# A change to a kernel

A Trainium2 kernel in raw Bass. Each change is traced through the code before it is run; then its result is given, and at the end why.

## The inputs

From the reference program:

~~~python
kernel_name = 'mk_adaln_ffn_d2_seqx_r4_6dad5e'
~~~

The reference program's inputs, by name, type and shape:

~~~text
x: float32 [8, 256, 1024]
itok_B_0_7: int32 [8]
itok_B_0_23: int32 [8]
L0_cond_W: float32 [1024, 1024]
L0_cond_Wr: float32 [8, 1024]
L0_cond_A: float32 [8, 16, 1024]
L0_cond_B: float32 [8, 1024, 16]
L0_ffn_route_w: float32 [8, 1024]
L0_ffn_A: float32 [8, 16, 1024]
L0_ffn_Bw: float32 [8, 1024, 16]
L1_cond_W: float32 [1024, 1024]
L1_cond_b: float32 [1024]
L1_cond_lora_As: float32 [32, 1024, 16]
L1_cond_lora_Bs: float32 [32, 16, 1024]
L1_ffn_W_base: float32 [1024, 1024]
L1_ffn_b_base: float32 [1024]
L1_ffn_W_router: float32 [8, 1024]
L1_ffn_A: float32 [8, 16, 1024]
L1_ffn_B: float32 [8, 1024, 16]
~~~

## The kernel

This version passes the check below. Parts that the changes do not touch are left out, as marked.

~~~python
from contextlib import ExitStack
import concourse.bass as bass
from concourse import mybir
P = 128
F32 = mybir.dt.float32
F32R = mybir.dt.float32r
U32 = mybir.dt.uint32
I32 = mybir.dt.int32
ALU = mybir.AluOpType
ACT = mybir.ActivationFunctionType
NB, TPB, K, E, R, D = 8, 2, 8, 8, 16, 1024
ER = E * R
RC = E + ER
MC = RC + D
ZC = R + RC
DW = 256
SW = (R + MC - DW) // 2
KH = K // 2
Y_OF = [(0, DW - ZC), (DW - ZC, SW), (DW - ZC + SW, SW)]
CHUNKS = [(0, DW - R), (DW - R, SW), (DW - R + SW, SW)]
def adaln_ffn(nc, xT, lang_ids, slot_ids, W0, R0, A0, B0, Bw, W1, b1, lora_As, lora_Bs, F0, F1, F2, b_base, B1, out):
    C0C = ER + E + RC
# ... lines 23 to 27 left out
    with ctx:
        def sb(name, shape, dt=F32, where=None):
            return (where or ctx).enter_context(nc.sbuf_tensor(name, shape, dt))
        def twin(name, shape, where=None):
            with ExitStack() as landing:
                raw = sb(f"{name}_raw", shape, where=landing)
            return sb(name, shape, F32R, where), raw
        def sem(name):
            return ctx.enter_context(nc.semaphore(name))
        C0hi = sb("C0hi", [P, K, C0C], F32R)
        C0lo, C0raw = twin("C0lo", [P, K, C0C])
        with ExitStack() as adapters:
# ... lines 40 to 48 stand in the diff
            ws_hi.append(sb("ws_hi1", [P, D], F32R, fold))
            ws.append(twin("ws_lo1", [P, D], fold))
        ws_lo = [t for t, _ in ws]
        ybuf = [sb(f"ybuf{i}", [P, D]) for i in range(2)]
        x_raw0 = sb("x_raw0", [P, 2 * D])
        ident = sb("ident", [P, P])
        iota = sb("iota", [P, E])
        ids = sb("ids", [1, 2 * NB], I32)
        lang = sb("lang", [P, NB], I32)
# ... lines 58 to 64 stand in the diff
        whThi, whTlo = sb("whThi", [P, 2 * P], F32R), sb("whTlo", [P, 2 * P], F32R)
        wzThi, wzTlo = sb("wzThi", [P, P], F32R), sb("wzTlo", [P, P], F32R)
        x_raw1 = sb("x_raw1", [P, 2 * D])
# ... lines 68 to 72 left out
        G0, G1, GT = gate_tiles("c"), gate_tiles("f"), gate_tiles("t")
        w1raw = x_raw1[:, D:2 * D]
        G, G_raw = [], []
        def right_factors(p):
            with ExitStack() as raw:
                G_raw.append(sb(f"G_raw{p}", [P, 7, 2, SW], where=raw))
            G.append(sb(f"G{p}", [P, 7, 2, SW], F32R))
        right_factors(0)
        Mdir = sb("Mdir", [P, 2, K, DW], F32R)
# ... lines 82 to 88 stand in the diff
        slot_u = [sb(f"left{i}", [P, 2, KH * P], F32R) for i in range(3)]
        hsT = [sb(f"hsT{i}", [96, P], F32R) for i in range(2)]
        with ExitStack() as first:
            R0T, R0raw = twin("R0T", [P, K, 2 * RC], first)
            R0Thi, R0Tlo, R0raw = R0T[:, :, 0:RC], R0T[:, :, RC:2 * RC], R0raw[:, :, RC:2 * RC]
            bs_hi_t, (bs_lo_t, bs_place) = sb("bs_hi_t", [P, D], F32R, first), twin("bs_lo_t", [P, D], first)
            with ExitStack() as landing:
                bs_raw = sb("bs_raw", [P, D], where=landing)
# ... lines 97 to 103 stand in the diff
            for c in (1, 2, 0):
                Wb_of[c] = [sb(f"WbThi{c}", [P, K, CHUNKS[c][1]], F32R, second),
                            *twin(f"WbTlo{c}", [P, K, CHUNKS[c][1]], second)]
# ... lines 107 to 116 stand in the diff
        banks = ctx.enter_context(nc.psum_tensor("banks", [P, 8, 512], F32))
        p0, pt = banks[:, 3, :], banks[:, 4, :]
# ... lines 119 to 124 stand in the diff
        memsets_done = sem("memsets_done")
# ... lines 126 to 137 left out
        c0_used = sem("c0_used")
        c0_half, c0_sum, c0_hi, c0_lo = sem("c0_half"), sem("c0_sum"), sem("c0_hi"), sem("c0_lo")
        d0w_done, d0w_hi, d0w_lo = sem("d0w_done"), sem("d0w_hi"), sem("d0w_lo")
# ... lines 141 to 146 stand in the diff
        g_hi, g_lo, m_kept = sem("g_hi"), sem("g_lo"), sem("m_kept")
        g2_raw, g2_hi, g2_lo = sem("g2_raw"), sem("g2_hi"), sem("g2_lo")
        g3_raw, g3_hi, g3_lo = sem("g3_raw"), sem("g3_hi"), sem("g3_lo")
        x_in = [sem(f"x_in{i}") for i in range(2)]
        e_in, f_in, as_in = sem("e_in"), sem("f_in"), sem("as_in")
        as_hi, as_lo = sem("as_hi"), sem("as_lo")
        xT_hi, xT_lo = sem("xT_hi"), sem("xT_lo")
        p0_done, h1_done = sem("p0_done"), sem("h1_done")
        g0_step, g1_step, top_step = sem("g0_step"), sem("g1_step"), sem("top_step")
        lg0_ready, lg1_ready, lgt_ready = (sem(n) for n in ("lg0_ready", "lg1_ready", "lgt_ready"))
        maxt_ready = sem("maxt_ready")
# ... lines 158 to 163 stand in the diff
        m_ident, x2_in = sem("m_ident"), [sem(f"x2_in{i}") for i in range(2)]
# ... lines 165 to 170 left out
        lora_done, y_act, y_dve = sem("lora_done"), sem("y_act"), sem("y_dve")
        y_out = [sem(f"y_out{i}") for i in range(2)]
        block = ctx.enter_context(nc.Block())
        def rows(t, k):
            return t[:, k * P:(k + 1) * P]
# ... lines 176 to 200 left out
        def direct(which, row):
            return Mdir[:, which, row, R:DW]
        def m_lo_at(s, step):
            return 7 * (s // 2) + 3 * (s % 2) + step if s < 4 else 11 + s
# ... lines 205 to 210 stand in the diff
        C0_BANKS = [3, 5, 3, 5]
        d0w = banks[:, 7, 0:2 * RC]
# ... lines 213 to 240 left out
        A_ORDER = [("A11", 0, 0, 2), ("A21", 1, 0, 4), ("A12", 0, 1, 5), ("A22", 1, 1, 3)]
# ... lines 242 to 247 left out
        def wait_earlier(eng, s, n):
            if not isinstance(n, int) or n > 0:
                eng.wait_ge(s, n)
        @block.sync
        def _(sp):
# ... lines 253 to 262 left out
            def load_w0(j):
                load(W0_HOME[j][2][:, :], W0[j], w0_in[j])
# ... lines 265 to 291 left out
            def store_fe(c):
                s = slice(CHUNKS[c][0], CHUNKS[c][0] + CHUNKS[c][1])
                sp.wait_ge(fe_hi, c + 1)
                sp.wait_ge(fe_lo, c + 1)
                sp.dma_start(fe_hi_dram[0:P, s], fe_keep[0][:, s].bitcast(F32)).then_inc(fe_stored, 16)
                sp.dma_start(fe_lo_dram[0:P, s], fe_keep[1][:, s].bitcast(F32)).then_inc(fe_stored, 16)
# ... lines 298 to 312 stand in the diff
            sp.wait_ge(w1_hi, 1)
            sp.wait_ge(w1_lo, 1)
            load_w1(3)
            sp.wait_ge(acc_step, 1)
# ... lines 317 to 320 left out
                load_w1(s)
# ... lines 322 to 331 stand in the diff
                if guard:
                    sp.wait_ge(as_hi, b)
                    sp.wait_ge(as_lo, b)
                sp.dma_start(asraw[:, :, :], src).then_inc(as_in, 16)
# ... lines 336 to 344 left out
            sp.dma_start(fe_hi_dram[P:P + 1, :], b_acc[0:1, :]).then_inc(fe_stored, 16)
            sp.dma_start(fe_lo_dram[P:P + 1, :], b_acc[32:33, :]).then_inc(fe_stored, 16)
            sp.wait_ge(fe_stored, 128)
# ... lines 348 to 360 stand in the diff
                    sp.dma_start(outf[bass.ds(m * P + half * P, P), :], ybuf[half][:, :]).then_inc(y_out[half], 16)
# ... lines 362 to 372 left out
                if not last:
                    sp.wait_ge(lora_done, b * 6 + 6)
# ... lines 375 to 387 left out
                sp.dma_start(rows_of[1][:, early:D], ybuf[1][:, early:D]).then_inc(y_out[1], 16)
                sp.wait_ge(y_dve, b * 3 + 3)
                sp.dma_start(rows_of[0][:, early:D], ybuf[0][:, early:D]).then_inc(y_out[0], 16)
# ... lines 391 to 402 left out
        def _(gp):
            gp.memset(ident[:, :], 0.0).then_inc(gp_step, 1)
            gp.wait_ge(gp_step, 1)
            gp.affine_select(out=ident[:, :], in_=ident[:, :], compare_op=ALU.not_equal, fill=1.0,
# ... lines 407 to 413 stand in the diff
            gp.dma_start(lang[:, :], lang_ids.rearrange("(a b) -> a b", a=1).broadcast_to([P, NB])).then_inc(lang_in, 16)
            gp.wait_ge(fe_stored, 96)
            gp.memset(b_acc[:, :], 0.0).then_inc(acc_step, 1)
            def sub(out_, a, b):
                return gp.tensor_tensor(out_, a, b, ALU.subtract)
            def xT_lo_part(t, half, raw):
                for h in range(2):
                    gp.wait_ge(xT_hi, t * 2 + h - 1)
                    sub(half_of(xs[1], h), raw_block(raw, half, h), half_of(xs[0], h).bitcast(F32)).then_inc(xT_lo, 1)
            def s_lo_part(q, turn, n):
                left = left_of(turn)[("S3", "S4")[n]]
                gp.wait_ge(s_hi, q * 4 + 3 + n)
                sub(left[:, 1, :], raw_block(x_raw[turn], 1, n), left[:, 0, :].bitcast(F32)).then_inc(s34_lo, 1)
            xT_lo_part(2, 0, x_raw[1])
            gp.wait_ge(m_kept, 4)
            gp.wait_ge(m_done, m_count(K - 1, 1))
# ... lines 430 to 432 left out
            gp.wait_ge(g2_raw, 1)
            sub(right_raw(2, T2), r22, right_raw(2, T1)).then_inc(g2_raw, 1)
            gp.wait_ge(g2_raw, 3)
# ... lines 436 to 457 left out
        def _(act):
            def hi_half(done, nth, dst, src, ready):
                act.wait_ge(done, nth)
                act.activation(dst, src, ACT.Copy).then_inc(ready, 1)
# ... lines 462 to 465 left out
            def w0_split(j):
                hi, _, raw = W0_HOME[j]
# ... lines 468 to 472 left out
            def c0_half_part(g):
                hi_half(c0_used, 2 * g + 2, c0_sum_of(g), c0_pair(g, 1), c0_half)
            def c0_part(g):
                hi_half(c0_sum, g + 1, C0hi[:, 2 * g:2 * g + 2, ER + E:C0C], c0_sum_of(g), c0_hi)
            def xT_part(t, half, raw, landed, nth):
                if not isinstance(t, int) or t > 2:
                    act.wait_ge(p0_done, t)
                act.wait_ge(landed, nth)
                for h in range(2):
                    act.activation(half_of(xs[0], h), raw_block(raw, half, h), ACT.Copy).then_inc(xT_hi, 1)
            def exp0(t):
                act.wait_ge(max0_ready, t + 1)
                act.activation(G0["ex"][:, :], G0["mx"][:, 0:1], ACT.Exp, bias=G0["mx"][:, 1:2], scale=-1.0)\
                   .then_inc(exp0_ready, 1)
            def exp1(t):
                act.wait_ge(max1_ready, t + 1)
                act.activation(G1["ex"][:, :], G1["mx"][:, 0:1], ACT.Exp, bias=G1["mx"][:, 1:2], scale=-1.0)\
                   .then_inc(exp1_ready, 1)
# ... lines 491 to 496 stand in the diff
            def a_part(q, turn, nth):
                name, i, j, free = A_ORDER[nth]
                wait_earlier(act, p_done, q * 7 - 7 + free if not isinstance(q, int) or q > 0 else 0)
                hi_half(x1_sum, q * 4 + (2 if nth < 2 else 4), left_of(turn)[name][:, 0, :],
                        raw_block(x_raw[turn], i, j), a_hi)
            def s_part(q, turn, nth):
                name = ("S1", "S2", "S3", "S4")[nth]
                if nth < 2:
                    wait_earlier(act, p_done, q * 7 - 1 + nth if not isinstance(q, int) or q > 0 else 0)
                elif nth == 2:
                    act.wait_ge(h1_done, q * 2 + 2)
                else:
                    act.wait_ge(p_done, q * 7 + 1)
                j = (1, 1, 0, 1)[nth]
                hi_half(s_raw, q * 4 + (1, 3, 2, 4)[nth], left_of(turn)[name][:, 0, :], raw_block(x_raw[turn], 1, j), s_hi)
# ... lines 512 to 516 left out
            def y_direct(b, half, nth=None):
                act.wait_ge(lora_done, b * 6 + (nth or 3 * half + 1))
# ... lines 519 to 536 left out
            def keep_fe(c):
                c0, n = CHUNKS[c]
                act.wait_ge(fe_done, c + 1)
                act.activation(fe_keep[0][:, c0:c0 + n], m_psum(0, c), ACT.Copy, scale=2.0).then_inc(fe_hi, 1)
            def keep(out_, src, ready):
                act.activation(out_, src, ACT.Copy).then_inc(ready, 1)
# ... lines 543 to 579 left out
            act.activation(D0hi[:, :], D0raw[:, :], ACT.Copy, scale=2.0).then_inc(d0w_hi, 1)
            w0_split(3)
            c0_half_part(0)
# ... lines 583 to 591 stand in the diff
            x_first(0)
            c0_half_part(2)
# ... lines 594 to 601 left out
            for s in range(2, LAST):
                par, row, p = s % 2, M_ROWS[s], s // 2
                if s == 3:
# ... lines 605 to 610 stand in the diff
                w1_split(s + 2)
                act.wait_ge(m_ident, s + 1)
                keep(direct(0, row), m_psum(par, 0), m_hi)
# ... lines 614 to 621 left out
                else:
                    keep(right(p, B21)[0], m_psum(par, 1), m_hi)
                    keep(right(p, B22)[0], m_psum(par, 2), m_hi)
                    for nth, which in enumerate((T3, T2, T4)):
                        act.wait_ge(m_lo, m_lo_at(s, 2 + nth))
                        keep(right(p, which)[0], right_raw(p, which), g_hi)
            for s in (LAST, K - 1):
# ... lines 629 to 641 stand in the diff
            act.wait_ge(m_ident, LAST + 1)
            keep(right(3, B11)[0], m_psum(0, 1), g3_hi)
            a_part(0, 0, 2)
            for nth, which in ((1, T1), (2, T3), (3, T2), (4, T4)):
                act.wait_ge(g2_raw, nth)
                keep(right(2, which)[0], right_raw(2, which), g2_hi)
            act.wait_ge(m_done, m_count(LAST, 2))
            act.wait_ge(g2_lo, 7)
# ... lines 650 to 682 stand in the diff
# ... lines 683 to 688 left out
                if has_a:
                    exp0(a + 1)
# ... lines 691 to 696 stand in the diff
# ... lines 697 to 715 left out
        def _(dve):
            def lo(out_, src, hi, scale=1.0):
                return dve.scalar_tensor_tensor(out=out_, in0=src, scalar=scale, in1=hi.bitcast(F32),
                                                op0=ALU.mult, op1=ALU.subtract)
# ... lines 720 to 726 left out
            def w0_split(j):
                hi, low, raw = W0_HOME[j]
# ... lines 729 to 740 left out
            def c0_add(g):
                dve.wait_ge(c0_half, g + 1)
                dve.tensor_tensor(c0_sum_of(g), c0_pair(g, 0), c0_sum_of(g), ALU.add).then_inc(c0_sum, 1)
# ... lines 744 to 758 left out
            def spread(out_, h, g):
                return dve.tensor_tensor(out_.rearrange("p (e r) -> p e r", e=E), h.rearrange("p (e r) -> p e r", e=E),
                                         g[:, :].unsqueeze(2).broadcast_to([P, E, R]), ALU.mult)
            def gates0(t, b, meanwhile=None):
                dve.wait_ge(p0_done, t + 1)
                dve.tensor_tensor(G0["lg"][:, :], p0[:, ER:ER + E], bias[:, bass.ds(b * E, E)], ALU.add).then_inc(lg0_ready, 1)
                iota_there()
                dve.wait_ge(lg0_ready, t + 1)
                gates_from(G0, G0["lg"][:, :], t, g0_step, max0_ready, exp0_ready, meanwhile)
                wait_earlier(dve, thg_done, t)
                spread(hg[:, :], p0[:, 0:ER], G0["g"]).then_inc(hg_ready, 1)
            def gates_from(G, logits, t, step, max_ready, exp_ready, meanwhile=None):
# ... lines 771 to 781 left out
                dve.tensor_scalar(G["den"][:, :], G["ex"][:, :], 1.0, None, ALU.add).then_inc(step, 1)
# ... lines 783 to 792 left out
                dve.tensor_tensor(G["g"][:, :], G["ga"][:, :], G["gb"][:, :], ALU.add).then_inc(step, 1)
                at(8)
            def gates1(t, half, meanwhile):
                dve.wait_ge(z1_done, t + 1)
                dve.tensor_copy(G1["lg"][:, :], zd[half][:, R:R + E]).then_inc(lg1_ready, 1)
                iota_there()
                dve.wait_ge(lg1_ready, t + 1)
# ... lines 800 to 818 stand in the diff
                dve.tensor_scalar(GT["g"][:, :], iota[:, :], GT["ixf"][:, 0:1], GT["mx"][:, 0:1],
# ... lines 820 to 826 stand in the diff
            def whT_part(t, half):
                dve.wait_ge(whT_hi, t + 1)
                s = slice(half * P, (half + 1) * P)
                lo(whTlo[:, s], pt_wh, whThi[:, s]).then_inc(whT_lo, 1)
            def wzT_part(t):
                dve.wait_ge(wzT_hi, t + 1)
                lo(wzTlo[:, :], pt_wz, wzThi[:, :]).then_inc(wzT_lo, 1)
            def x1_add(q, g, raw, bank):
                dve.wait_ge(x1w_done, q * 4 + g + 1)
                dve.tensor_tensor(raw_quarter(raw, g), by_half(bank), raw_quarter(raw, g), ALU.add).then_inc(x1_sum, 1)
            def a_part(q, turn, nth, place=None):
                name, i, j, _ = A_ORDER[nth]
                left = left_of(turn)[name]
                dve.wait_ge(a_hi, q * 4 + (nth if place is None else place) + 1)
                lo(left[:, 1, :], raw_block(x_raw[turn], i, j), left[:, 0, :]).then_inc(a_lo, 1)
            def s_part(q, turn, nth):
                left = left_of(turn)[("S1", "S2")[nth]]
                dve.wait_ge(s_hi, q * 4 + nth + 1)
                lo(left[:, 1, :], raw_block(x_raw[turn], 1, 1), left[:, 0, :]).then_inc(s12_lo, 1)
            def s_sums(q, turn, nths):
                raw = x_raw[turn]
                A11r, A12r, A21r, A22r = (raw_block(raw, i, j) for i in range(2) for j in range(2))
                for nth in nths:
                    if nth == 0:
                        dve.wait_ge(a_lo, q * 4 + 4)
                        dve.tensor_tensor(A22r, A21r, A22r, ALU.add).then_inc(s_raw, 1)
                    elif nth == 1:
                        dve.tensor_tensor(A21r, A11r, A21r, ALU.subtract).then_inc(s_raw, 1)
                    elif nth == 2:
                        dve.wait_ge(s12_lo, q * 2 + 1)
                        dve.tensor_tensor(A22r, A22r, A11r, ALU.subtract).then_inc(s_raw, 1)
                    else:
                        dve.wait_ge(s12_lo, q * 2 + 2)
                        dve.tensor_tensor(A22r, A12r, A22r, ALU.subtract).then_inc(s_raw, 1)
# ... lines 861 to 875 left out
            def keep_p167(b):
                dve.wait_ge(p_done, b * 7 + 6)
                add_y(1, 1, cb, p1_of(), c_kept)
# ... lines 879 to 927 left out
            def lo_right(p, which, src, ready=None):
                hi, low = right(p, which)
                ins = lo(low, src, hi)
# ... lines 931 to 982 left out
            dve.tensor_tensor(D0raw[:, :], d0w[:, 0:RC], D0raw[:, :], ALU.add).then_inc(d0w_sum, 1)
            dve.wait_ge(d0w_hi, 1)
            lo(D0lo[:, :], D0raw[:, :], D0hi[:, :], 2.0).then_inc(d0w_lo, 1)
            w0_split(3)
            c0_add(0)
# ... lines 988 to 1000 stand in the diff
# ... lines 1001 to 1012 left out
            gates0(1, 0)
# ... lines 1014 to 1020 stand in the diff
            for g in range(2):
                x1_add(0, g, x_raw0, X1W_FIRST[g])
# ... lines 1023 to 1041 stand in the diff
            dve.wait_ge(g3_hi, 1)
            lo_right(3, B11, m_psum(0, 1), g3_lo)
            a_part(0, 0, 2, 1)
            for nth, which in enumerate((T1, T3, T2, T4)):
                dve.wait_ge(g2_hi, nth + 4)
                dve.wait_ge(g2_raw, 3 if nth < 2 else 4)
# ... lines 1048 to 1053 stand in the diff
            dve.wait_ge(g3_hi, 3)
# ... lines 1055 to 1058 left out
            dve.wait_ge(g3_hi, 4)
# ... lines 1060 to 1069 stand in the diff
                    lo_right(3, which, right_raw(3, which), g3_lo)
# ... lines 1071 to 1081 stand in the diff
                    y_c22(b - 1)
                hs_part(m + 1, 1)
                if has_a:
# ... lines 1085 to 1100 left out
                if has_a:
# ... lines 1102 to 1117 stand in the diff
                    a_part(q, 1 - turn, 2)
                    a_part(q, 1 - turn, 3)
                if has_a:
# ... lines 1121 to 1135 left out
        def _(pe):
            def three(out_, l, r, start, stop, **kw):
                pe.matmul(out_, l[0], r[0], start=start, stop=False, **kw)
                pe.matmul(out_, l[0], r[1], start=False, stop=False, **kw)
                return pe.matmul(out_, l[1], r[0], start=False, stop=stop, **kw)
            def with_both(out_, l, r, start, stop):
                n = out_.shape[-1] // 2
                pe.matmul(out_, l[0], r, start=start, stop=False, skip_group_check=True)
                return pe.matmul(out_[:, 0:n], l[1], r[:, 0:n], start=False, stop=stop, skip_group_check=True)
            def small0(t, left, landed):
                pe.wait_ge(xT_lo, landed)
                for k in range(K):
                    ins = three(p0[:, 0:C0C], left(k), (C0hi[:, k, :], C0lo[:, k, :]),
                                k == 0, k == K - 1, skip_group_check=True)
                ins.then_inc(p0_done, 1)
            def turn_small(s, nth, dst, src, done):
                pe.wait_ge(s, nth)
# ... lines 1153 to 1160 stand in the diff
                                (whThi[:, :], whTlo[:, :]), n == 0, n == 1, skip_group_check=True)
# ... lines 1162 to 1167 stand in the diff
                                (Wb_of[c][0][:, k, :], Wb_of[c][1][:, k, :]), k == 0, k == K - 1)
                if k1 == K:
                    ins.then_inc(m_done, 1)
# ... lines 1171 to 1195 left out
            for c in range(3):
                if c == 1:
                    pe.wait_ge(m_lo, m_lo_at(0, 3))
                for k in range(K):
                    ins = three(m_psum(0, c), split_of(bs_hi_t, bs_lo_t, k),
# ... lines 1201 to 1205 left out
            for j in range(K):
                ins = with_both(d0w, split_of(b0hi, b0lo, j), R0T[:, j, :], j == 0, j == K - 1)
            ins.then_inc(d0w_done, 1)
            for k in range(K):
# ... lines 1210 to 1212 left out
                for j in range(K):
                    ins = with_both(banks[:, C0_BANKS[k // 2] + k % 2, 0:2 * RC], split_of(W0_HOME[k][0], W0_HOME[k][1], j),
# ... lines 1215 to 1236 left out
            for s in range(4, LAST):
# ... lines 1238 to 1242 left out
                if s == 5:
                    for g in range(2, 4):
                        pe.wait_ge(x1_sum, g - 1)
# ... lines 1246 to 1254 left out
            for s in (LAST, K - 1):
                pe.wait_ge(w1_lo, s - 1)
                pe.wait_ge(m_lo, m_lo_at(s - 2, 1))
# ... lines 1258 to 1281 stand in the diff
                PRODUCTS = [("A11", B11, ca, True), ("S2", T2, cb, True), ("A22", T4, ce, True), ("S1", T1, cd, True),
# ... lines 1283 to 1287 left out
                def before(i):
                    if i == 0:
                        wait_earlier(pe, y_act, b * 3 - 1 if not first else 0)
                    elif i == 1:
                        pe.wait_ge(s12_lo, b * 2 + 2)
                        wait_earlier(pe, y_dve, b * 3 if not first else 0)
                        if first:
                            pe.wait_ge(g3_lo, 3)
                    elif i == 2:
                        wait_earlier(pe, y_dve, b * 3 - 1 if not first else 0)
                    elif i == 3:
                        wait_earlier(pe, y_dve, b * 3 - 2 if not first else 0)
# ... lines 1300 to 1307 left out
                def main_to(until):
                    for step in range(done[0], until):
                        if step < 2 * K:
# ... lines 1311 to 1321 left out
                            ins = three(zd[half][:, :], (rows(left[name][:, 0, :], k % KH), rows(left[name][:, 1, :], k % KH)),
                                        (Mdir[:, 0, k, :], Mdir[:, 1, k, :]), k == 0, k == K - 1, skip_group_check=True)
                            if k == K - 1:
                                ins.then_inc(h1_done, 1)
                        else:
# ... lines 1327 to 1335 left out
                            ins = three(bank, (rows(left[name][:, 0, :], k), rows(left[name][:, 1, :], k)),
                                        right(k, which), fresh and k == 0, k == KH - 1, skip_group_check=True)
                            if k == KH - 1:
                                ins.then_inc(p_done, 1)
                        done[0] = step + 1
# ... lines 1341 to 1368 stand in the diff
                adapter(m, 0)
                turn_hs(m + 1)
                main_to(21 + late)
# ... lines 1372 to 1388 left out
                pe.wait_ge(f_in, b * 48 + 48 + 32)
# ... lines 1390 to 1404 left out
                if has_a:
                    pe.wait_ge(whT_lo, a + 2)
                    for g in range(4):
                        if g == 1:
                            pe.wait_ge(y_act, b * 3 + 1)
                        elif g > 1:
# ... lines 1411 to 1418 stand in the diff
                pe.wait_ge(c_kept, b * 3 + 3)
                lora(m + 1, 1, 2)
                if not has_a:
# ... lines 1422 to 1433 left out
def kernel(**inputs):
# ... lines 1435 to 1464 left out
    for name, t in laid.items():
        a = _np.ascontiguousarray(t)
        arrays[f"in_{name}_dram"] = a
        args.append(nc.dram_tensor(f"in_{name}_dram", a.shape, _mybir.dt.from_np(a.dtype), kind="ExternalInput").ap())
# ... lines 1469 to 1472 left out
~~~

## The check

Each version is built for the chip and then run in the instruction-level simulator with its race detector on. The run must end, and the outputs must be finite and agree with the reference within bounds. A version can fail by a data race, a semaphore race, a deadlock, NaN or inf, wrong values, a read of memory that it has not written, or a refusal by the build. The simulator fills memory that was never written with NaN and refuses most reads of bytes that still belong to an earlier tile.

## Change 1, to the kernel above

~~~diff
--- before.py
+++ after.py
@@ -40,9 +40,10 @@
             b0hi, (b0lo, b0raw) = sb("b0hi", [P, D], F32R, adapters), twin("b0lo", [P, D], adapters)
         BwThi = sb("BwThi", [P, D], F32R)
         BwTlo, BwTraw = twin("BwTlo", [P, D])
-        D0hi = sb("D0hi", [P, RC], F32R)
-        D0lo, D0raw = twin("D0lo", [P, RC])
-        Ebuf = sb("Ebuf", [96, RC], F32R)
+        D0T, D0Traw = twin("D0T", [P, 2 * RC])
+        D0hi, D0lo, D0raw = D0T[:, 0:RC], D0T[:, RC:2 * RC], D0Traw[:, RC:2 * RC]
+        z_sum = sb("z_sum", [P, RC])
+        Ebuf = sb("Ebuf", [96, DW - R], F32R)
         asraw = sb("asraw", [P, K, R])
         ws_hi, ws = [sb("ws_hi0", [P, D], F32R)], [twin("ws_lo0", [P, D])]
         with ExitStack() as fold:
@@ -58,7 +59,7 @@
         langf = sb("langf", [P, NB])
         bias = sb("bias", [P, NB * E])
         bcol = sb("bcol", [P, K])
-        ones = sb("ones", [P, P])
+        ones = sb("ones", [P, P], F32R)
         hs = sb("hs", [P, 96], F32R)
         hg, wh, wz = sb("hg", [P, ER]), sb("wh", [P, ER]), sb("wz", [P, ER])
         hgThi, hgTlo = sb("hgThi", [P, P], F32R), sb("hgTlo", [P, P], F32R)
@@ -82,7 +83,7 @@
         with ExitStack() as fe:
             fe_keep = [sb("fe_keep_hi", [P, MC], F32R, fe), sb("fe_keep_lo", [P, MC], F32R, fe)]
         with ExitStack() as fold:
-            b_acc = sb("b_acc", [P, MC], where=fold)
+            b_lo, b_acc = twin("b_lo", [P, MC], fold)
             with ExitStack() as second_tile:
                 xT_second = [sb("xT_second_hi", [P, D], F32R, second_tile), *twin("xT_second_lo", [P, D], second_tile)]
             m_raw = sb("m_raw", [P, 4, SW], where=fold)
@@ -97,7 +98,7 @@
             w0s_hi, w0s = sb("w0s_hi", [P, D], F32R, first), twin("w0s_lo", [P, D], first)
         right_factors(1)
         w0_own, w0_ws, w0_bs = (w0s_hi, *w0s), [(ws_hi[i], *ws[i]) for i in range(2)], (bs_hi_t, bs_lo_t, bs_place)
-        W0_HOME = [w0_own, w0_ws[0], w0_ws[1], w0_bs, (b0hi, b0lo, b0raw), w0_own, xT_second, w0_ws[1]]
+        W0_HOME = [w0_own, w0_ws[0], w0_ws[1], w0_bs, (b0hi, b0lo, b0raw), w0_own, w0_ws[1], xT_second]
         xT_first = [w0_bs, xT_second]
         with ExitStack() as second:
             Wb_of = [None, None, None]
@@ -107,10 +108,13 @@
         B1Thi, (B1Tlo, B1raw) = ws_hi[0], ws[0]
         right_factors(2)
         right_factors(3)
-        Fbuf = sb("Fbuf", [96, D], F32R)
+        Fbuf = sb("Fbuf", [96, 2 * SW], F32R)
         slot_late = sb("left3", [P, 2, KH * P], F32R)
         xs = [sb("xThi", [P, D], F32R), sb("xTlo", [P, D], F32R)]
-        slot_early = [sb(f"left{i}", [P, 2, KH * P], F32R) for i in (4, 5)]
+        slot_early = [sb("left4", [P, 2, KH * P], F32R)]
+        with ExitStack() as late:
+            b_hi = sb("b_hi", [P, 2, 400], F32R, late)
+        slot_early.append(sb("left5", [P, 2, KH * P], F32R))
         x_raw = [x_raw0, x_raw1]
         LX, LY = [slot_early[0], slot_late], [slot_u[1], slot_u[0]]
         LZ, LV = slot_early[1], slot_u[2]
@@ -119,6 +123,7 @@
         zd = [banks[:, i, 0:DW] for i in (0, 7)]
         ca, cb, cd, ce = (banks[:, i, 0:SW] for i in (5, 1, 2, 6))
         x1w = banks[:, 0, :]
+        z_lo = p0[:, C0C:C0C + RC]
         pt_h1, pt_hg, pt_wz, pt_wh = (pt[:, P * i:P * (i + 1)] for i in range(4))
         ident_ready = sem("ident_ready")
         gp_step = sem("gp_step")
@@ -141,6 +146,7 @@
         d0w_half, d0w_sum = sem("d0w_half"), sem("d0w_sum")
         fe_done, fe_hi, fe_lo, fe_stored = sem("fe_done"), sem("fe_hi"), sem("fe_lo"), sem("fe_stored")
         acc_step = sem("acc_step")
+        bsum_hi, bsum_lo = sem("bsum_hi"), sem("bsum_lo")
         bias_done, brow_hi, brow_lo = sem("bias_done"), sem("brow_hi"), sem("brow_lo")
         w1_hi, w1_lo = sem("w1_hi"), sem("w1_lo")
         m_done, m_hi, m_lo = sem("m_done"), sem("m_hi"), sem("m_lo")
@@ -158,6 +164,7 @@
         max0_ready, max1_ready = sem("max0_ready"), sem("max1_ready")
         exp0_ready, exp1_ready = sem("exp0_ready"), sem("exp1_ready")
         hg_ready, thg_done, hgT_hi, hgT_lo = sem("hg_ready"), sem("thg_done"), sem("hgT_hi"), sem("hgT_lo")
+        z_rest, z_clear = sem("z_rest"), sem("z_clear")
         z0_done, wh_ready, twh_done = sem("z0_done"), sem("wh_ready"), sem("twh_done")
         whT_hi, whT_lo = sem("whT_hi"), sem("whT_lo")
         x1w_done, x1_sum = sem("x1w_done"), sem("x1_sum")
@@ -205,6 +212,9 @@
         def m_hi_at(s, step):
             return 3 * s + step if s < 4 else 9 + s
         BIAS_PARTS = [(0, 400, 0), (400, 400, 5), (800, MC - 800, 0)]
+        def bias_split(c):
+            c0, n, _ = BIAS_PARTS[c]
+            return b_hi[:, c % 2, 0:n], b_lo[:, c0:c0 + n], b_acc[:, c0:c0 + n]
         def bias_psum(c):
             _, n, bank = BIAS_PARTS[c]
             return banks[:, bank, 0:n]
@@ -298,15 +308,15 @@
             store_fe(0)
             sp.wait_ge(fe_done, 3)
             load_w0(3)
-            store_fe(1)
             sp.wait_ge(d0w_done, 1)
             load_w0(4)
-            store_fe(2)
             sp.wait_ge(c0_used, 1)
             load_w0(5)
+            store_fe(1)
+            store_fe(2)
+            sp.wait_ge(c0_used, 3)
+            load_w0(6)
             sp.wait_ge(fe_stored, 96)
-            load_w0(6)
-            sp.wait_ge(c0_used, 3)
             load_w0(7)
             sp.wait_ge(c0_used, 5)
             load(BwTraw[:, :], Bw, bw_in)
@@ -322,10 +332,10 @@
             blocks = [(0, fe_hi_dram), (32, fe_lo_dram), (64, fe_hi_dram)]
             def load_e(b):
                 for p, src in blocks:
-                    sp.dma_start(Ebuf[p:p + R, :].bitcast(F32), src[bass.ds(b * R, R), 0:RC]).then_inc(e_in, 16)
+                    sp.dma_start(Ebuf[p:p + R, :].bitcast(F32), src[bass.ds(b * R, R), 0:DW - R]).then_inc(e_in, 16)
             def load_fb(b):
                 for p, src in blocks:
-                    sp.dma_start(Fbuf[p:p + R, :].bitcast(F32), src[bass.ds(b * R, R), RC:MC]).then_inc(f_in, 16)
+                    sp.dma_start(Fbuf[p:p + R, :].bitcast(F32), src[bass.ds(b * R, R), DW - R:MC]).then_inc(f_in, 16)
             def load_as(b, guard):
                 slot = sp.value_load(ids[0:1, bass.ds(NB + b, 1)], min_val=0, max_val=lora_As.shape[0] - 1)
                 src = lora_As[bass.ds(slot, 1), :, :].rearrange("s p (k r) -> p (s k) r", k=K)
@@ -348,13 +358,13 @@
             sp.wait_ge(memsets_done, 2)
             load_e(0)
             for p, src in blocks[0:2]:
-                sp.dma_start(Ebuf[p + R:p + R + 1, :].bitcast(F32), src[P:P + 1, 0:RC]).then_inc(e_in, 16)
+                sp.dma_start(Ebuf[p + R:p + R + 1, :].bitcast(F32), src[P:P + 1, 0:DW - R]).then_inc(e_in, 16)
             sp.wait_ge(m_done, m_count(LAST, 2))
             load(B1raw[:, :], B1, b1_in)
             sp.wait_ge(memsets_done, 3)
             load_fb(0)
             for p, src in blocks[0:2]:
-                sp.dma_start(Fbuf[p + R:p + R + 1, :].bitcast(F32), src[P:P + 1, RC:MC]).then_inc(f_in, 16)
+                sp.dma_start(Fbuf[p + R:p + R + 1, :].bitcast(F32), src[P:P + 1, DW - R:MC]).then_inc(f_in, 16)
             def slot_dmas(b, turn, last, more_x):
                 m = b * 2
                 def store(half):
@@ -407,7 +417,7 @@
                              base=0, pattern=[[-1, P]], channel_multiplier=1).then_inc(ident_ready, 1)
             gp.iota(iota[:, :], pattern=[[1, E]], base=0, channel_multiplier=0,
                     allow_small_or_imprecise_dtypes=True).then_inc(gp_step, 1)
-            gp.memset(ones[:, :], 1.0).then_inc(gp_step, 1)
+            gp.memset(ones[:, :].bitcast(F32), 1.0).then_inc(gp_step, 1)
             gp.dma_start(ids[0:1, 0:NB], lang_ids.rearrange("(a b) -> a b", a=1)).then_inc(ids_in, 16)
             gp.dma_start(ids[0:1, NB:2 * NB], slot_ids.rearrange("(a b) -> a b", a=1)).then_inc(ids_in, 16)
             gp.wait_ge(wf_hi, 5)
@@ -491,6 +501,9 @@
             def hgT_part(t):
                 wait_earlier(act, z0_done, t)
                 hi_half(thg_done, t + 1, hgThi[:, :], pt_hg, hgT_hi)
+            def z_part(t):
+                wait_earlier(act, wh_ready, t)
+                hi_half(z0_done, t + 1, z_sum[:, :], z_lo, z_rest)
             def whT_part(t, half):
                 wait_earlier(act, x1w_done, (t - half) * 2)
                 hi_half(twh_done, t + 1, whThi[:, half * P:(half + 1) * P], pt_wh, whT_hi)
@@ -583,9 +596,8 @@
             c0_part(0)
             w0_split(4)
             w0_split(5)
-            act.wait_ge(c0_used, 2)
+            c0_half_part(1)
             w1_split(2)
-            c0_half_part(1)
             w0_split(6)
             c0_part(1)
             w0_split(7)
@@ -605,6 +617,8 @@
                     whT_part(0, 0)
                     exp0(1)
                     hgT_part(1)
+                if s < 4:
+                    z_part(s - 2)
                 if s == 4:
                     whT_part(1, 1)
                 act.wait_ge(m_done, m_count(s, 2))
@@ -629,13 +643,19 @@
                 act.wait_ge(m_done, m_count(s, 0))
                 keep(direct(0, M_ROWS[s]), m_psum(s % 2, 0), m_hi)
             act.wait_ge(acc_step, 1 + 6 * K)
+            for c in range(2):
+                keep(bias_split(c)[0], bias_split(c)[2], bsum_hi)
             xT_part(2, 0, x_raw[1], x2_in[0], 16)
             as_part(0)
             for c, (c0, n, _) in enumerate(BIAS_PARTS):
                 if c == 2:
                     a_part(0, 0, 0)
+                    exp0(2)
+                    hgT_part(2)
                 act.wait_ge(bias_done, c + 1)
                 keep(b_acc[0:64, c0:c0 + n].bitcast(F32R), bias_psum(c)[0:64, :], brow_hi)
+                if c == 0:
+                    keep(bias_split(2)[0], bias_split(2)[2], bsum_hi)
             act.wait_ge(m_done, m_count(K - 1, 1))
             for which, i in ((B11, 0), (B21, 2), (B22, 3)):
                 keep(right(2, which)[0], m_raw[:, i, :], g2_hi)
@@ -650,33 +670,32 @@
             act.wait_ge(fe_stored, 128)
             a_part(0, 0, 1)
             a_part(0, 0, 3)
+            s_part(0, 0, 0)
             act.wait_ge(m_done, 3 * K)
             keep(right_raw(3, T3), m_psum(0, 2), g3_hi)
             act.wait_ge(m_ident, K)
             keep(right(3, B22)[0], m_psum(1, 2), g3_hi)
             keep(right(3, B21)[0], m_psum(1, 1), g3_hi)
+            s_part(0, 0, 1)
             for nth, which in ((1, T1), (2, T3), (3, T2), (4, T4)):
                 act.wait_ge(g3_raw, nth)
                 keep(right(3, which)[0], right_raw(3, which), g3_hi)
-            s_part(0, 0, 0)
             def slot(b, turn, has_a, has_n):
                 m, a, n, q = b * 2, b * 2 + 2, b * 2 + 4, b + 1
                 if not isinstance(b, int) or b > 0:
                     s_part(b, turn, 1)
-                if has_a:
+                if isinstance(b, int) and b == 0:
+                    xT_part(a + 1, 1, x_raw[1 - turn], x2_in[1], 16)
+                elif has_a:
                     exp0(a)
-                if isinstance(b, int) and b == 0:
-                    s_part(b, turn, 1)
-                if has_a:
-                    if isinstance(b, int) and b == 0:
-                        xT_part(a + 1, 1, x_raw[1 - turn], x2_in[1], 16)
-                    else:
-                        xT_part(a + 1, 1, x_raw[1 - turn], x_in[1], b * 16)
+                    xT_part(a + 1, 1, x_raw[1 - turn], x_in[1], b * 16)
                     hgT_part(a)
                 if isinstance(b, int) and b == 0:
                     act.wait_ge(b1_in, 16)
                     act.activation(B1Thi[:, :], B1raw[:, :], ACT.Copy, scale=2.0).then_inc(b1_hi, 1)
                 s_part(b, turn, 2)
+                if has_a:
+                    z_part(a)
                 hsT_part(m, 0)
                 hsT_part(m + 1, 1)
                 if has_a:
@@ -691,6 +710,8 @@
                     hgT_part(a + 1)
                 if has_n:
                     xT_part(n, 0, x_raw[turn], x_in[0], b * 16 + 16)
+                if has_a:
+                    z_part(a + 1)
                 y_direct(b, 0)
                 wzT_part(m + 1)
                 if has_a:
@@ -800,19 +821,22 @@
                 gates_from(G1, G1["lg"][:, :], t, g1_step, max1_ready, exp1_ready, meanwhile)
                 wait_earlier(dve, twz_done, t)
                 spread(wz[:, :], zd[half][:, R + E:ZC], G1["g"]).then_inc(wz_ready, 1)
-            def top1(t):
+            def clear_z():
+                dve.memset(z_lo, 0.0).then_inc(z_clear, 1)
+            def top1(t, clear=True):
                 TOP = 3
                 def at(n):
                     dve.wait_ge(top_step, t * TOP + n)
-                z = ER + E
-                dve.wait_ge(z0_done, t + 1)
-                dve.tensor_copy(GT["lg"][:, :], p0[:, z:z + E]).then_inc(lgt_ready, 1)
+                dve.wait_ge(z_rest, t + 1)
+                dve.tensor_tensor(z_sum[:, :], p0[:, ER + E:C0C], z_sum[:, :], ALU.add).then_inc(lgt_ready, 1)
+                if clear:
+                    clear_z()
                 iota_there()
                 dve.wait_ge(lgt_ready, t + 1)
-                dve.max(GT["mx"][:, :], GT["lg"][:, :]).then_inc(maxt_ready, 1)
+                dve.max(GT["mx"][:, :], z_sum[:, 0:E]).then_inc(maxt_ready, 1)
                 iota_there()
                 dve.wait_ge(maxt_ready, t + 1)
-                dve.max_index(GT["ix"][:, :], GT["mx"][:, :], GT["lg"][:, :]).then_inc(top_step, 1)
+                dve.max_index(GT["ix"][:, :], GT["mx"][:, :], z_sum[:, 0:E]).then_inc(top_step, 1)
                 at(1)
                 dve.tensor_copy(GT["ixf"][:, :], GT["ix"][:, 0:2]).then_inc(top_step, 1)
                 at(2)
@@ -820,7 +844,7 @@
                                   ALU.is_equal, ALU.mult).then_inc(top_step, 1)
                 at(3)
                 wait_earlier(dve, twh_done, t)
-                spread(wh[:, :], p0[:, z + E:C0C], GT["g"]).then_inc(wh_ready, 1)
+                spread(wh[:, :], z_sum[:, E:RC], GT["g"]).then_inc(wh_ready, 1)
             def hgT_part(t):
                 dve.wait_ge(hgT_hi, t + 1)
                 lo(hgTlo[:, :], pt_hg, hgThi[:, :]).then_inc(hgT_lo, 1)
@@ -988,13 +1012,15 @@
             c0_part(0)
             w0_split(4)
             w0_split(5)
+            c0_add(1)
             w1_split(2)
-            c0_add(1)
             w0_split(6)
             c0_part(1)
             w0_split(7)
             x_first(0)
             c0_add(2)
+            dve.wait_ge(c0_sum, 3)
+            clear_z()
             c0_part(2)
             c0_add(3)
             c0_part(3)
@@ -1014,7 +1040,7 @@
             b_times(4, 5)
             hgT_part(1)
             b_times(5, 8)
-            top1(1)
+            top1(1, clear=False)
             fold_rows(3)
             whT_part(1, 1)
             b_times(8, 11)
@@ -1023,19 +1049,32 @@
             fold_rows(4)
             for g in range(2, 4):
                 x1_add(0, g, x_raw0, X1W_FIRST[g])
+                if g == 2:
+                    dve.wait_ge(x1_sum, 3)
+                    clear_z()
             b_times(11, 2 * K)
             fold_rows(5)
             for s in (LAST, K - 1):
                 dve.wait_ge(m_hi, m_hi_at(s, 1))
                 lo(direct(1, M_ROWS[s]), m_psum(s % 2, 0), direct(0, M_ROWS[s])).then_inc(m_lo, 1)
+            def bias_lo(c):
+                hi, low, total = bias_split(c)
+                dve.wait_ge(bsum_hi, c + 1)
+                lo(low, total, hi).then_inc(bsum_lo, 1)
+            bias_lo(0)
+            bias_lo(1)
             as_part(0)
             for c, (c0, n, _) in enumerate(BIAS_PARTS):
                 if c == 2:
                     a_part(0, 0, 0, 0)
                     add_ident(LAST)
+                    gates0(2, 1)
+                    hgT_part(2)
                 dve.wait_ge(brow_hi, c + 1)
                 lo(b_acc[32:64, c0:c0 + n].bitcast(F32R), bias_psum(c)[32:64, :], b_acc[32:64, c0:c0 + n])\
                     .then_inc(brow_lo, 1)
+                if c == 0:
+                    bias_lo(2)
             for nth, (which, i) in enumerate(((B11, 0), (B21, 2), (B22, 3))):
                 dve.wait_ge(g2_hi, nth + 1)
                 lo_right(2, which, m_raw[:, i, :], g2_lo)
@@ -1048,6 +1087,9 @@
                 lo_right(2, which, right_raw(2, which), g2_lo)
             a_part(0, 0, 1, 2)
             a_part(0, 0, 3, 3)
+            s_sums(0, 0, (0, 1))
+            s_part(0, 0, 0)
+            s_sums(0, 0, (2,))
             add_ident(K - 1)
             dve.wait_ge(g3_hi, 2)
             sub(right_raw(3, T1), right_raw(3, T3), m_psum(0, 1), g3_raw)
@@ -1060,10 +1102,7 @@
             dve.wait_ge(g3_raw, 3)
             sub(right_raw(3, T4), m_psum(1, 1), right_raw(3, T2), g3_raw)
             lo_right(3, B21, m_psum(1, 1), g3_lo)
-            s_sums(0, 0, (0, 1))
-            def first_sums():
-                s_part(0, 0, 0)
-                s_sums(0, 0, (2,))
+            s_part(0, 0, 1)
             def lo_last(factors):
                 for which in factors:
                     dve.wait_ge(g3_hi, {T1: 5, T3: 6, T2: 7, T4: 8}[which])
@@ -1071,11 +1110,12 @@
             def slot(b, turn, has_a, has_n):
                 m, a, n, q = b * 2, b * 2 + 2, b * 2 + 4, b + 1
                 raw = x_raw[1 - turn]
-                if has_a:
-                    gates0(a, q, first_sums if b == 0 else None)
-                s_part(b, turn, 1)
+                if b > 0:
+                    if has_a:
+                        gates0(a, q)
+                    s_part(b, turn, 1)
                 hs_part(m, 0)
-                if has_a:
+                if has_a and b > 0:
                     hgT_part(a)
                 if b > 0:
                     y_c21(b - 1)
@@ -1102,16 +1142,21 @@
                     hgT_part(a + 1)
                 keep_p15(b)
                 if has_a:
-                    top1(a + 1)
+                    top1(a + 1, clear=False)
                 wzT_part(m + 1)
                 if has_a:
                     whT_part(a + 1, 1)
                     as_part(q)
                 if has_a:
+                    if b == 0:
+                        keep_p167(b)
                     for g in range(3):
                         x1_add(q, g, raw, X1W[g])
+                    dve.wait_ge(x1_sum, q * 4 + 3)
+                    clear_z()
                     a_part(q, 1 - turn, 0)
-                keep_p167(b)
+                if b > 0:
+                    keep_p167(b)
                 if has_a:
                     x1_add(q, 3, raw, X1W[3])
                     a_part(q, 1 - turn, 1)
@@ -1153,8 +1198,8 @@
                 pe.transpose(dst, src, ident[:, :]).then_inc(done, 1)
             def add_lora0(t):
                 pe.wait_ge(hgT_lo, t + 1)
-                three(p0[:, ER + E:C0C], (hgThi[:, :], hgTlo[:, :]), (D0hi[:, :], D0lo[:, :]), False, True,
-                      skip_group_check=True).then_inc(z0_done, 1)
+                pe.wait_ge(z_clear, t + 1)
+                with_both(p0[:, ER + E:C0C + RC], (hgThi[:, :], hgTlo[:, :]), D0T[:, :], False, True).then_inc(z0_done, 1)
             def ffn0(q, g, bank):
                 for n in range(2):
                     ins = three(bank[:, n * 2 * P:(n + 1) * 2 * P], split_of(BwThi, BwTlo, 2 * g + n),
@@ -1162,6 +1207,8 @@
                 ins.then_inc(x1w_done, 1)
             def first_tile(t):
                 return lambda k: (rows(xT_first[t][0], k), rows(xT_first[t][1], k))
+            def main_tile(k):
+                return rows(xs[0], k), rows(xs[1], k)
             def m_steps(par, c, k0, k1):
                 for k in range(k0, k1):
                     ins = three(m_psum(par, c), split_of(ws_hi[par], ws_lo[par], k),
@@ -1258,24 +1305,28 @@
                 m_chunk(s % 2, 0)
             pe.wait_ge(m_kept, 2)
             m_chunk(0, 1)
-            pe.wait_ge(acc_step, 1 + 6 * K)
+            pe.wait_ge(bsum_lo, 2)
             pe.wait_ge(gp_step, 3)
             pe.wait_ge(m_lo, m_lo_at(K - 1, 1))
             def bias_part(c):
-                c0, n, _ = BIAS_PARTS[c]
-                pe.matmul(bias_psum(c), ones[:, :], b_acc[:, c0:c0 + n], start=True, stop=True).then_inc(bias_done, 1)
+                hi, low, _ = bias_split(c)
+                pe.matmul(bias_psum(c), ones[:, :], hi, start=True, stop=False)
+                pe.matmul(bias_psum(c), ones[:, :], low, start=False, stop=True).then_inc(bias_done, 1)
             bias_part(0)
             bias_part(1)
+            pe.wait_ge(z_clear, 3)
+            small0(2, main_tile, 2)
             pe.wait_ge(m_kept, 4)
             m_chunk(1, 1)
+            turn_small(hg_ready, 3, pt_hg, hg[:, :], thg_done)
             pe.wait_ge(brow_lo, 1)
+            pe.wait_ge(bsum_lo, 3)
             bias_part(2)
             m_chunk(0, 2)
+            add_lora0(2)
             m_chunk(1, 2)
             pe.wait_ge(brow_lo, 3)
             pe.wait_ge(bias_step, 3)
-            def main_tile(k):
-                return rows(xs[0], k), rows(xs[1], k)
             def slot(b, turn, has_a, has_n, first=False):
                 m, a, n, q = b * 2, b * 2 + 2, b * 2 + 4, b + 1
                 left = left_of(turn)
@@ -1341,28 +1392,30 @@
                 def lora(t, half, part):
                     y0, w = Y_OF[part]
                     y, s = ((dir_y(0), ca, cd), (dir_y(1), ce, cb))[half][part], slice(y0, y0 + w)
-                    three(y, (wzThi[:, :], wzTlo[:, :]), (B1Thi[:, s], B1Tlo[:, s]), False, False,
-                          skip_group_check=True)
-                    pe.matmul(y, hsT[half][:, :], Fbuf[:, s], start=False, stop=True, skip_group_check=True)\
-                      .then_inc(lora_done, 1)
+                    ins = three(y, (wzThi[:, :], wzTlo[:, :]), (B1Thi[:, s], B1Tlo[:, s]), False, part == 0,
+                                skip_group_check=True)
+                    if part:
+                        f = slice((part - 1) * w, part * w)
+                        ins = pe.matmul(y, hsT[half][:, :], Fbuf[:, f], start=False, stop=True, skip_group_check=True)
+                    ins.then_inc(lora_done, 1)
                 def turn_hs(t):
                     pe.wait_ge(hs_ready, t + 1)
                     pe.transpose(pt_h1[0:96, :], hs[:, :].bitcast(F32), ident[:, :]).then_inc(ths_done, 1)
                 def adapter(t, half):
                     pe.wait_ge(hsT_ready, t + 1)
                     pe.wait_ge(e_in, b * 48 + 48 + 32)
-                    pe.matmul(zd[half][:, R:ZC], hsT[half][:, :], Ebuf[:, :], start=False, stop=True,
+                    pe.matmul(zd[half][:, R:DW], hsT[half][:, :], Ebuf[:, :], start=False, stop=True,
                               skip_group_check=True).then_inc(z1_done, 1)
-                if has_a:
-                    pe.wait_ge(x1_sum, b * 4 + 3)
+                if has_a and not first:
+                    pe.wait_ge(z_clear, a + 1)
                     small0(a, main_tile, a * 2)
                 pe.wait_ge(as_lo, b + 1)
                 late = 3 if first else 0
                 main_to(14 + late)
-                if has_a:
+                if has_a and not first:
                     turn_small(hg_ready, a + 1, pt_hg, hg[:, :], thg_done)
                 main_to(17 + late)
-                if has_a:
+                if has_a and not first:
                     add_lora0(a)
                 turn_hs(m)
                 main_to(19 + late)
@@ -1411,8 +1464,11 @@
                             pe.wait_ge(x1_sum, q * 4 + g - 1)
                         ffn0(q, g, X1W[g])
                         main_to((42, 43, 44, 44)[g] if first else (39, 40, 42, 43)[g])
-                        if g < 2:
+                        if g < 2 and has_n:
                             lora(m + 1, 1, g)
+                    if not has_n:
+                        lora(m + 1, 1, 0)
+                        lora(m + 1, 1, 1)
                 if not has_a:
                     lora(m + 1, 1, 1)
                 main_to(44 if has_a else 42)
~~~

### Trace

1. Hunks in order.
- D0hi/D0lo become halves of `D0T` [P,272]; `z_sum` [P,136] is new; `Ebuf` widens to [96,240].
- `ones` becomes F32R; `b_acc` becomes the raw twin of `b_lo`; `W0_HOME` entries 6 and 7 swap.
- `Fbuf` becomes [96, 2*SW]; `b_hi` [P,2,400] overlays `left5`; `z_lo = p0[:, C0C:C0C+RC]` lies in bank 3.
- New semaphores `bsum_hi`, `bsum_lo`, `z_rest`, `z_clear`; new helper `bias_split`.
- SP: stores of fe and loads w0(5..7) reordered; E and F loads cut at column DW-R.
- GpSimd: `ones` memset through a bitcast.
- ACT: `z_part`, c0 reorder, z_part at s=2,3, bias splits, `exp0(2)` and `hgT_part(2)` moved ahead of the slots, s_parts moved.
- DVE: `clear_z`, `top1` through `z_sum`, bias_lo, `gates0(2, 1)` moved ahead, sums moved, `keep_p167` moved for b==0.
- PE: `add_lora0` through `with_both`, split bias matmuls, `small0(2, main_tile, 2)`, turn and add_lora0(2) ahead of the slots, `lora` and `adapter` widths.

2. Shapes. ER=128, RC=8+128=136, C0C=128+8+136=272. `z_lo` is columns 272..408 of a 512-column bank, so it is inside. `p0[:, ER+E:C0C+RC]` is 136..408, 272 columns, the same as `D0T`; `n` is 136, so the second matmul covers 136..272 with D0hi. hi·hi and lo·hi land in the main part, hi·lo in `z_lo`. The three products of the removed `three` are all there.

3. Does `z_lo` start clean? `small0` has `k == 0` as start, which clears the bank's written-bits on the quadrants it touches (the Trainium skill's PSUM page), so the later start=False write to columns 272..408 overwrites there, and a memset to 0 agrees with either case. Counts: clear 1 follows `c0_add(2)`; clear 2 is in top1(0), if the unseen call keeps the default; top1(1) has clear=False; clear 3 follows x1_add g==2. add_lora0(0) waits 1, add_lora0(1) waits 2, and `pe.wait_ge(z_clear, 3)` precedes tile 2. Then top1(2) gives 4 for tile 3, and the slot's x1 loop gives 5, which small0(4) awaits as a+1=5. The counts close.

4. Is bank 3 free at clear 3? The removed `pe.wait_ge(x1_sum, b * 4 + 3)` gave 3 for the first slot as the point where p0 was free again, and the memset waits `x1_sum` 3. That agrees.

5. `z_part(t)` waits `wh_ready` t and then `z0_done` t+1, and writes `z_sum` after the last spread has read it. `top1` waits `z_rest` t+1 before adding in place. The max waits `lgt_ready`, and the spread follows `at(3)`. This closes.

6. Bias path. ACT keeps parts 0 and 1 into b_hi[:,0] and b_hi[:,1], and part 2 into slot 0 after `bias_done` 1. bias_part(0) has by then read b_hi slot 0; `bias_lo(0)` has read it too, since bias_part(0) waits `bsum_lo` 2. Part 2 waits `bsum_lo` 3. Does the brow keep overwrite b_acc before bias_lo reads it? It waits `bias_done` c+1, behind the `bsum_lo` wait of that part. This closes. `ones` is 1.0, which is the same in F32R.

7. The moved `small0(2, main_tile, 2)`. `main_tile(k)` reads xs[0] and xs[1]. Inside it, `pe.wait_ge(xT_lo, landed)` with landed = 2. The removed call was `small0(a, main_tile, a * 2)`, which for a=2 waited 4. Is 2 enough now?

8. Count `xT_lo`. xT_lo_part gives two increments a tile, from t=2 on. Its own wait is `gp.wait_ge(xT_hi, t * 2 + h - 1)`: for t=2 that is 3 and 4, so `xT_hi` stands at 2 after tiles 0 and 1, one increment each. For `xT_lo`, the slot waits a*2: for a=4 it is 8. Tiles 2, 3 and 4 give 6, and tile 5's halves go into the same xs after p0_done 5, so the other two must come from the first tiles. Thus `xT_lo` is 1 after tile 0, 2 after tile 1, 3 and 4 after the halves of tile 2. A wait for 2 is met by tiles 0 and 1 alone, whose data lie in `xT_first`, not in xs.

9. Does another PE wait order the read? Before it on PE:
- `bsum_lo` 2: ACT issues the two bsum_hi keeps and only then `xT_part(2, 0, x_raw[1], x2_in[0], 16)`. DVE raises bsum_lo from those keeps. Neither depends on xs.
- `gp_step` 3: ident, iota and ones, all early on GpSimd.
- `m_lo` for K-1: DVE's low half of the direct factor, before bias_lo.
- `z_clear` 3: DVE after x1_add(0, 2), earlier still.
- `m_kept` 2, before m_chunk(0, 1); the printed writers of xs do not feed it, because ACT's keeps for s=4 raise it to 2, ahead of xT_part for tile 2; ACT's xT_part waits only `p0_done` 2 and `x2_in`, and GpSimd's part waits only `xT_hi` before it goes on to `gp.wait_ge(m_kept, 4)`.
- `pe.wait_ge(m_kept, 4)` stands after small0(2).
So no printed wait carries xT_part(2) or xT_lo_part(2) to PE's read.

10. Could timing or queue order save it? ACT, GpSimd and PE are independent instruction streams ordered only by semaphores (the Trainium skill's architecture overview). ACT writes xs[0] in two halves after `x2_in`, about when PE runs four bias matmuls; GpSimd then subtracts two halves into xs[1], at a slower rate. Nothing makes PE later. The writes by ACT and GpSimd and the reads by PE touch the same SBUF bytes with no order. On a schedule where PE is first it also reads xs before its first write, since the earlier tiles used `xT_first`; the unordered pair exists on every schedule.

11. Correction of scope: step 8 rests partly on unseen x_first. If x_first did not raise `xT_lo`, the previous wait of 4 for tile 2 would need tile 3's increments, while `xT_part(3)` waits `p0_done` 3, which small0(2) itself gives. That would be a deadlock in a passing kernel, so x_first does raise it twice in all.

12. Remaining places.
- Deadlock ahead of this? bias_part(2) waits `brow_lo` 1 and `bsum_lo` 3; DVE gives both in c==0, before gates0(2, 1), which waits `p0_done` 3 from small0(2). PE's `hg_ready` 3 comes before bias_part(2), and gates0(2) does not need bias_part(2). ACT's `exp0(2)` precedes its wait for `bias_done` 3. No cycle appears.
- The later `small0(a, main_tile, a * 2)` keeps its count.
- `W0_HOME` swap: w0(6) waits `c0_used` 3, which covers w0(2) in the same home. w0(7) waits `fe_stored` 96. The writes of tile 1's x into xT_second are left out, so whether their guard covers w0(7) cannot be told.
- lora part 0 stops after the `three`, as Ebuf now carries columns R..DW of the adapter output, 240 wide, equal to 136 + 104. Parts 1 and 2 use Fbuf 0..SW and SW..2*SW. Consistent.

13. Weighing. The space, the counts of `z_clear`, the bias split and the widths hold. The wait of 2 on `xT_lo` in the moved small0(2) falls two short of tile 2's halves, and nothing else orders the writes of xs by ACT and GpSimd against PE's read. The race detector is expected to report that pair. The forecast is a data race on xThi/xTlo.

Verdict before the run: it fails with a data race (chance of passing: 4 in 100).

### Result

The version failed with a data race.

~~~text
RaceCondition: Single-core race (core 0)
READ(xThi) without proper synchronization with prior op WRITE(xThi) which is Activation instruction #89, but this READ is only synchronized with Activation instructions through #88.
Prior Instruction I-894 : ACT Activation wait:S[x2_in0]>=16 out=[dt.float32r@xThi_set:[[1024, 128], [1, 512]]] in=[dt.float32@x_raw1_set:[[2048, 128], [1, 512]], 0, 1, 0] func=ActivationFunctionType.Copy  update:S[xT_hi]++1
Current Instruction I-4344 :  PE Matmult wait:S[xT_lo]>=2 out=[dt.float32@banks_set+1536:[[4096, 128], [1, 272]]] in=[dt.float32r@C0hi_set:[[2176, 128], [1, 272]], dt.float32r@xThi_set:[[1024, 128], [1, 128]]] start_tensor_calc=True stop_tensor_calc=False tile_size=(128, 128) tile_position=(0, 0) 
~~~

## Trying a fix

Steps 7 to 9 of the trace found this. The Matmult I-4344 of `small0(2, main_tile, 2)` waits `S[xT_lo]>=2`, which tiles 0 and 1 meet, while I-894, Activation #89, writes `xThi`. A repair has to wait for the fourth increment, as the removed call did.

~~~diff
--- before.py
+++ after.py
@@ -1316,5 +1316,5 @@
             bias_part(1)
             pe.wait_ge(z_clear, 3)
-            small0(2, main_tile, 2)
+            small0(2, main_tile, 4)
             pe.wait_ge(m_kept, 4)
             m_chunk(1, 1)
~~~

GpSimd raises `xT_lo` to 4 only after its waits for `xT_hi` 3 and 4, so one wait covers both halves of xThi and xTlo. No printed wait on that path needs a later PE instruction: ACT needs `acc_step`, `x2_in` and `p0_done` 2. The left-out load behind `x2_in` could hide a cycle, and a race in the `b_hi` overlay or the exchanged W0 homes could still appear; both seem less likely than a pass. Chance of passing: 86 in 100.

The patched version passed the check.

The run confirms that `xT_lo` reaches 4 without a deadlock and that neither the `b_hi` overlay nor the exchanged W0 homes races in the simulator; the patched version was not run on a chip. The forecast's "ACT needs `acc_step`, `x2_in` and `p0_done` 2" is wrong: `xT_part` waits `p0_done` only for `t > 2`. The patch cures the fault, keeps the early `small0` and gives up no part of the change.

## Why change 1 failed

Engines run in parallel and synchronize only through semaphores, as the Trainium skill's architecture overview states, so a wait on a count protects a read, where no other wait does, only if it cannot be met before an increment that is ordered after the writes of the data read. Before the change `small0(a, main_tile, a * 2)` supplied 4 for a = 2, and so covered both halves of tile 2. A chip could read stale or partial xs as well; not run there.

The trace in hindsight. The forecast of a race was right. Steps 7 to 9 decided it, by the pair on xThi. Step 10's "the unordered pair exists on every schedule" stands, while its early-read case was not run.

Step 9 has one slip: "ACT's xT_part waits only `p0_done` 2 and `x2_in`". The guard `t > 2` skips the wait on `p0_done` for tile 2, so only `x2_in` is waited there. The conclusion is the same, since neither wait orders PE's read after ACT's write.

Step 12 is right in "240 wide, equal to 136 + 104": `zd[half][:, R:DW]` is 16..256, and ZC = 152 leaves 104.

Steps 3 and 8 leaned on left-out calls (top1(0), `x_first`); step 3 said so itself, and step 11 said so for step 8. The pass of the patched version agrees with the count of `xT_lo` for tile 2, and settles w0(7) for the simulator.

To carry over. When a call that waits on a running semaphore count is moved out of a loop and its argument is written as a constant, recompute the constant from the old formula at that trip, and check that the count cannot be reached before the increments that follow the writes of the data now read, unless another wait orders those writes before the read.
